# A change to a kernel

A Trainium2 kernel in raw Bass for eight cores. Each change is traced through the code before it is run; then its result is given, and at the end why.

## The inputs

From the reference program:

~~~python
kernel_name = 'mk_prb_d1_jaxref_2048_725d24'
~~~

The reference program's inputs, by name, type and shape, before any split over the cores:

~~~text
L0_attn_x: float32 [2, 4096, 2048]
L0_attn_norm_w: float32 [2048]
L0_attn_wq: float32 [2048, 2048]
L0_attn_wk: float32 [2048, 2048]
L0_attn_wv: float32 [2048, 2048]
L0_attn_wo: float32 [2048, 2048]
L0_attn_qA: float32 [16, 2048]
L0_attn_qB: float32 [2048, 16]
L0_attn_kA: float32 [16, 2048]
L0_attn_kB: float32 [2048, 16]
L0_attn_vA: float32 [16, 2048]
L0_attn_vB: float32 [2048, 16]
L0_attn_oA: float32 [16, 2048]
L0_attn_oB: float32 [2048, 16]
L0_ffn_SU_ug: float32 [2048]
L0_ffn_SU_dp: float32 [8192]
L0_ffn_Wscale_ug: float32 [16384]
L0_ffn_Wscale_dp: float32 [2048]
L0_ffn_W_up: float32 [8192, 2048]
L0_ffn_W_gate: float32 [8192, 2048]
L0_ffn_W_down: float32 [2048, 8192]
~~~

## The kernel

This version passes the check below. Parts that the changes do not touch are left out, as marked.

~~~python
import numpy as np
import ml_dtypes
from contextlib import ExitStack
import concourse.bass as bass
import concourse.mybir as mybir
from concourse.bass_utils import run_bass_kernel_spmd
F32 = mybir.dt.float32
BF16 = mybir.dt.bfloat16
AF = mybir.ActivationFunctionType
ALU = mybir.AluOpType
BF_NP = ml_dtypes.bfloat16
D = 2048
NT = 16
NCORES = 8
NTILE = 12
NI = 128
def _popcount_mat():
    i = np.arange(128)
    a = i[:, None] & i[None, :]
    pc = np.zeros_like(a)
    v = a.copy()
    while v.any():
        pc += v & 1
# ... lines 24 to 27 left out
def _masks_bf16(gamma):
# ... lines 29 to 33 left out
    for qt in range(5):
        m = std.copy()
# ... lines 36 to 39 left out
def _ropes_f32(gamma):
    half = 64
    theta = 1.0 / 10000.0 ** (np.arange(half, dtype=np.float64) / half)
    th = np.concatenate([theta, theta])[:, None]
    scale = 128.0 ** -0.25
# ... lines 45 to 64 left out
        [np.asarray(m, np.float32).T for m in (qB, kB, vB, oB)], axis=1))
def _units():
    units, after = [], {}
    def put(i, *u):
# ... lines 69 to 83 stand in the diff
        units += [("v", g, c, 0) for c in range(6)]
        units += [("q", g, hh, s) for hh in range(2) for s in range(2)]
    return units, after
def _pair_ops(pairs, places, spares):
    at = [list(range(places)) for _ in range(2)]
    made = [[0] * places for _ in range(2)]
    fresh = [[True] * places for _ in range(2)]
    spare = [[(s, 0) for s in spares] for _ in range(2)]
# ... lines 92 to 123 left out
def _z_plan():
    ready, plan = [], []
    for m in range(64):
        q = m - 2
        if q >= 0:
            for s in range(6):
                if (q + 1) % (2 << s):
                    break
                base, half = q + 1 - (2 << s), 1 << s
# ... lines 133 to 149 left out
def build_nc():
    nc = bass.Bass("TRN2", target_bir_lowering=False)
    def din(name, shape, dt=F32):
        return nc.dram_tensor(name, shape, dt, kind="ExternalInput").ap()
# ... lines 154 to 163 left out
    x1scr_d = nc.dram_tensor("x1scr", [128, 16384], BF16, kind="Internal").ap()
    accscr_d = nc.dram_tensor("accscr", [1024, D], F32, kind="Internal").ap()
    es = ExitStack()
    with es:
        def sb(name, shape, dt):
            return es.enter_context(nc.sbuf_tensor(name, shape, dt))[:]
        def sem(name):
            return es.enter_context(nc.semaphore(name))
        big = sb("big", [128, 65536], BF16)
        rx = sb("rx", [128, 17408], BF16)
# ... lines 174 to 178 left out
        identf_s = sb("identf_s", [128, 128], F32)
# ... lines 180 to 183 left out
        stats_s = sb("stats", [128, 168], F32)
        smax_s = sb("smax", [128, 8], F32)
# ... lines 186 to 189 left out
        pL_t = es.enter_context(nc.psum_tensor("pL", [128, 1024], F32))
        pM_t = es.enter_context(nc.psum_tensor("pM", [128, 512], F32))
        pN_t = es.enter_context(nc.psum_tensor("pN", [128, 1024], F32))
        d_vec, d_id, d_const, d_la, d_lb, d_lo = (sem("d_vec"), sem("d_id"), sem("d_const"), sem("d_la"),
                                                  sem("d_lb"), sem("d_lo"))
        d_h, d_rope, d_mask = sem("d_h"), sem("d_rope"), sem("d_mask")
        d_x = [sem("d_x0"), sem("d_x1"), sem("d_x2")]
        d_w = [sem("d_w0"), sem("d_w1"), sem("d_w2"), sem("d_w3")]
        d_hx, d_lbo, d_x1st, d_x1a, d_x1b = (sem("d_hx"), sem("d_lbo"), sem("d_x1st"), sem("d_x1a"),
                                             sem("d_x1b"))
        d_xs = [sem("d_xs%d" % i) for i in range(16)]
        d_as0, d_as1, d_wsb = sem("d_as0"), sem("d_as1"), sem("d_wsb")
        d_al = [sem("d_al%d" % i) for i in range(8)]
        d_out = [sem("d_out%d" % i) for i in range(8)]
        t_tr, t_bc, t_un, t_fw = sem("t_tr"), sem("t_bc"), sem("t_un"), sem("t_fw")
        t_sc, t_pt, t_av = sem("t_sc"), sem("t_pt"), sem("t_av")
        t_s1o, t_o, t_r, t_h, t_dj, t_dw = (sem("t_s1o"), sem("t_o"), sem("t_r"), sem("t_h"), sem("t_dj"),
# ... lines 207 to 214 stand in the diff
                                                  sem("v_z"), sem("v_pair"))
        v_de, v_dn = sem("v_de"), sem("v_dn")
        a_sd, a_sd2, a_x0, a_xn, a_s1, a_rot = (sem("a_sd"), sem("a_sd2"), sem("a_x0"), sem("a_xn"),
                                                sem("a_s1"), sem("a_rot"))
        a_vev, a_fw, a_exp, a_pt, a_ao = (sem("a_vev"), sem("a_fw"), sem("a_exp"), sem("a_pt"),
                                          sem("a_ao"))
        a_s1p = sem("a_s1p")
        a_s1o, a_aff, a_g, a_zh = sem("a_s1o"), sem("a_aff"), sem("a_g"), sem("a_zh")
        g_z = sem("g_z")
# ... lines 224 to 226 left out
        h_all = at(0, 24576).rearrange("p (f t) -> p f t", f=16)
        x0_all = at(98304, 16384).rearrange("p (f t) -> p f t", f=16)
        def h_tile(f, c0, w):
            return big[:, f * 1536 + c0: f * 1536 + c0 + w]
# ... lines 231 to 238 left out
        xstage = [at(65536, 4096).bitcast(F32), at(73728, 4096).bitcast(F32), rw[:, 12288:16384].bitcast(F32)]
        def ao_tile(hd, c0, w):
            if hd in (2, 3):
                return rx[:, 14336 + (hd - 2) * 1024 + c0: 14336 + (hd - 2) * 1024 + c0 + w]
# ... lines 243 to 249 left out
        lb_s = rx[:, 0:2048]
        s1_k = [rx[:, 2048 + n * 512: 2560 + n * 512] for n in range(3)]
        s1_v = [rx[:, 13824:14336], s1x, gring[:, 1024:1536]]
        s1_q = [None, gring[:, 0:512], gring[:, 512:1024]]
        def rot_buf(n):
            return rx[:, 3584 + (n % 4) * 512: 4096 + (n % 4) * 512]
        def suh(f):
            return rx[:, 5632 + f * 128: 5760 + f * 128]
        def xn_buf(i):
            return rx[:, 7680 + (i % 3) * 2048: 9728 + (i % 3) * 2048]
        masks_s = rx[:, 7680:10880]
        ebuf = [rx[:, 10880:11520], rx[:, 11520:12160]]
        atbuf = [rx[:, 12160:12800], rx[:, 12800:13440]]
        def x1_tile(f, c0, w):
            return rx[:, f * 1024 + c0: f * 1024 + c0 + w]
        wsb_s = rx[:, 0:4096].bitcast(F32)
        down_s = [rx[:, 4096 + t * 1024: 5120 + t * 1024].bitcast(F32) for t in range(8)]
        dtmp = [rx[:, 12288:13312].bitcast(F32), rx[:, 13312:14336].bitcast(F32)]
        diag = [zspare[:, q * 256:(q + 1) * 256].bitcast(F32) for q in range(4)]
        def gbuf(n):
            return gring[:, (n % 3) * 512:(n % 3) * 512 + 512]
        xplace = [at(98304 + f * 2048, 1024) for f in range(16)] + [rx[:, 16384:17408], zspare]
        zplace = [at(m * 2048, 1024) for m in range(64)] + [rx[:, 16384:17408], zspare]
        def wslot(s, a, b):
            return rw[:, s * 4096 + a: s * 4096 + b]
        normw_v = vecs_s[:, 0:16]
        suug_v = vecs_s[:, 16:32]
        wscup_v = vecs_s[:, 32:96]
        wscg_v = vecs_s[:, 96:160]
        sudp_v = vecs_s[:, 160:224]
# ... lines 280 to 286 stand in the diff
            if b < 5:
                return pL_t[:, (b - 3) * 512 + lo: (b - 3) * 512 + hi]
            if b == 5:
                return pM_t[:, lo:hi]
            return pN_t[:, (b - 6) * 512 + lo: (b - 6) * 512 + hi]
        lnp = [pL_t[:].bitcast(BF16), pN_t[:].bitcast(BF16)]
        pS = pL_t[:, 0:640]
        pT = pM_t[:].bitcast(BF16)[:, 0:640]
        U, AFTER = _units()
        NU = len(U)
        IDX = {u: n for n, u in enumerate(U)}
        CNT, seen = {}, {"s1": 0, "qk": 0, "v": 0}
        for u in U:
            kd = "qk" if u[0] in "qk" else u[0]
            CNT[u] = seen[kd]
# ... lines 302 to 308 stand in the diff
        def fw_done(f):
            return (16 + f) // 2 + 1
        def unit_tile(u):
            kind, g, a, b = u
            if kind == "k":
# ... lines 314 to 324 left out
        WL = [(kind, g) for g in range(8) for kind in "kvq"]
# ... lines 326 to 330 left out
        def consumed(w):
            kind, g = w
            if kind == "k":
                return t_un, IDX["k", g, 1, 2] + 1
            if kind == "v":
                return t_un, IDX["v", g, 5, 0] + 1
            if kind == "q":
                return t_un, IDX["q", g, 1, 1] + 1
            if kind == "o":
                return t_o, (8, 16, 40, 48)[g // 2]
            if kind == "u":
                return t_r, 8 * g + 7
            if kind == "g":
                return t_r, 8 * g + 8
            if g % 8 == 7:
                return t_dw, g + 1
            return t_dj, g // 8 * 7 + g % 8 + 1
        XOPS, XAT, XMADE = _pair_ops(_x_plan(), 16, [16, 17])
        ZOPS, ZAT, ZMADE = _pair_ops(_z_plan()[0], 64, [64, 65])
        LASTO = {(NU + n) % 3: n for n in range(45, 48)}
        def prog_sync(sy):
            for i in range(NTILE):
                if i >= 3:
                    sy.wait_ge(v_bn, 4 * (i - 2))
                    sy.wait_ge(a_xn, i - 2)
                sy.dma_start(out=xstage[i % 3], in_=xs_d[i * 128:(i + 1) * 128, :]).then_inc(d_x[i % 3], 16)
                if i == 0:
                    sy.dma_start(out=vecs_s, in_=vecs_d).then_inc(d_vec, 16)
                    sy.dma_start(out=identb_s, in_=identb_d).then_inc(d_id, 16)
                if i == 2:
                    sy.dma_start(out=identf_s, in_=identf_d).then_inc(d_const, 16)
                    sy.dma_start(out=onesf_s, in_=onesf_d).then_inc(d_const, 16)
                if i == 6:
                    sy.dma_start(out=h128_s, in_=h128_d).then_inc(d_h, 16)
                if i in (3, 7, 10):
                    c0 = (3, 7, 10).index(i) * 512
                    sy.dma_start(out=cos_s[:, c0:c0 + 512], in_=ropes_d[:, c0:c0 + 512]).then_inc(d_rope, 16)
                    sy.dma_start(out=sin_s[:, c0:c0 + 512], in_=ropes_d[:, 1536 + c0:2048 + c0]).then_inc(d_rope, 16)
            sy.wait_ge(t_tr, NTILE)
            sy.dma_start(out=masks_s, in_=masks_d).then_inc(d_mask, 16)
            for f in range(16):
                sy.wait_ge(v_bf, XMADE[0][f])
                sy.dma_start(out=x1scr_d[:, f * 1024:(f + 1) * 1024], in_=xplace[XAT[f]]).then_inc(d_x1st, 16)
            sy.wait_ge(d_x1st, 256)
            for n in range(14):
                if n == 2:
                    sy.wait_ge(t_un, NU)
                t, c0 = n % 8, n // 8 * 1024
                sy.dma_start(out=ostage[n], in_=xs_d[512 + t * 128:640 + t * 128, c0:c0 + 1024]).then_inc(d_xs[n], 16)
            sy.wait_ge(t_av, NI)
            for f in range(14):
                sy.dma_start(out=x1_tile(f, 0, 1024), in_=x1scr_d[:, f * 1024:(f + 1) * 1024]).then_inc(d_x1a, 16)
            for t in range(8):
                sy.wait_ge(v_oadd, 18 + 2 * t)
                sy.dma_start(out=accscr_d[t * 128:(t + 1) * 128, 0:1024], in_=ostage[t]).then_inc(d_as0, 16)
            sy.wait_ge(d_as0, 128)
            for n in (14, 15):
                t = n - 8
                sy.dma_start(out=ostage[n], in_=xs_d[512 + t * 128:640 + t * 128, 1024:2048]).then_inc(d_xs[n], 16)
            for t in range(8):
                if t == 7:
                    sy.wait_ge(t_o, 48)
                    for f in (14, 15):
                        sy.dma_start(out=x1_tile(f, 0, 1024),
                                     in_=x1scr_d[:, f * 1024:(f + 1) * 1024]).then_inc(d_x1b, 16)
                sy.wait_ge(v_oadd, 41 + t)
                sy.dma_start(out=accscr_d[t * 128:(t + 1) * 128, 1024:2048], in_=ostage[8 + t]).then_inc(d_as1, 16)
            sy.wait_ge(t_r, 256)
            sy.wait_ge(d_as1, 128)
            sy.dma_start(out=wsb_s, in_=wsd_d).then_inc(d_wsb, 16)
            for cc in range(4):
                for t in range(8):
                    if cc >= 1:
                        sy.wait_ge(d_out[t], 16 * cc)
                    sy.dma_start(out=down_s[t], in_=accscr_d[t * 128:(t + 1) * 128, cc * 512:(cc + 1) * 512]
                                 ).then_inc(d_al[t], 16)
                for t in range(8):
                    sy.wait_ge(v_dn, 8 * cc + t + 1)
                    sy.dma_start(out=out_d[t * 128:(t + 1) * 128, cc * 512:(cc + 1) * 512], in_=down_s[t]
                                 ).then_inc(d_out[t], 16)
            for t in range(8):
                sy.wait_ge(d_out[t], 64)
        def prog_gpsimd(gp):
# ... lines 414 to 417 left out
            gp.wait_ge(d_x[2], 16)
# ... lines 419 to 422 left out
            for n, w in enumerate(WL):
                kind, g = w
                if n == 0:
                    gp.wait_ge(d_x[0], 32)
                if n == 1:
                    gp.wait_ge(d_x[2], 32)
                if n == 2:
                    gp.wait_ge(d_x[1], 48)
                if n == 3:
                    gp.wait_ge(a_xn, NTILE)
                    gp.dma_start(out=loraO_s, in_=loraO_d).then_inc(d_lo, 16)
                if n >= 4:
                    free, cnt = consumed(WL[n - 4])
                    gp.wait_ge(free, cnt)
                width = 3584 if kind == "o" else 4096
                gp.dma_start(out=wslot(n % 4, 0, width),
                             in_=WSRC[kind][g * 128:(g + 1) * 128, :]).then_inc(d_w[n % 4], 16)
                if w == ("o", 3):
                    gp.wait_ge(t_av, 112)
                    gp.dma_start(out=lbo_s[0:16, :], in_=loraB_d[:, 6144:8192]).then_inc(d_lbo, 16)
                    gp.dma_start(out=hx_s, in_=woX_d).then_inc(d_hx, 16)
        def prog_tensor(t):
# ... lines 445 to 448 left out
            def bank_free(n):
# ... lines 450 to 454 left out
                u = U[n - 3]
                if u[0] == "s1":
# ... lines 457 to 461 left out
            def unit(n, part, parts):
                u = U[n]
                kind, g, a, b = u
                bk = n % 3
                if part == 0:
# ... lines 467 to 473 stand in the diff
                    mm.then_inc(t_un, 1)
                    return
# ... lines 476 to 482 stand in the diff
                        half, f = e // 17, e % 17
                        chunk = 2 * a + half
                        dst = bank(bk, half * 256, half * 256 + 256)
                        if f < 16:
                            t.matmul(dst, h_tile(f, chunk * 128, 128), wslot(s, f * 256, f * 256 + 256),
                                     start=(f == 0), stop=False)
                            continue
                        if half == 0:
# ... lines 491 to 493 left out
                        mm = t.matmul(dst, s1_v[chunk // 4][:, c0:c0 + 128], lb_s[:, g * 256:(g + 1) * 256],
                                      start=False, stop=True)
                        if half == 1:
                            mm.then_inc(t_un, 1)
                    return
                hc = b * 512 + (512 if kind == "q" else 0)
                lo, hi = 17 * part // parts, 17 * (part + 1) // parts
                for f in range(lo, hi):
                    if f < 16:
                        t.matmul(bank(bk), wslot(s, f * 256 + a * 128, f * 256 + a * 128 + 128),
                                 h_tile(f, hc, 512), start=(f == 0), stop=False)
# ... lines 505 to 508 left out
                    t.matmul(bank(bk), lb_s[:, hd * 128:(hd + 1) * 128],
                             (s1_q if kind == "q" else s1_k)[hc // 512],
                             start=False, stop=True).then_inc(t_un, 1)
            def scores(i):
# ... lines 513 to 517 left out
                    t.wait_ge(a_fw, 16)
                q = q_buf(g, hh, qt * 128, 128)
                t.matmul(pS[:, 0:512], q, k_buf(g, hh, qt * 128, 512), start=True, stop=True)
                t.matmul(pS[:, 512:640], q, k_buf(g, hh, qt * 128 + 512, 128),
                         start=True, stop=True).then_inc(t_sc, 1)
            def turn(i):
                t.wait_ge(v_nrm, i + 1)
                if i >= 1:
                    t.wait_ge(a_pt, i)
                else:
                    t.wait_ge(v_tab, 6)
                for c in range(5):
                    tr = t.transpose(pT[:, c * 128:(c + 1) * 128], ebuf[i % 2][:, c * 128:(c + 1) * 128],
                                     identb_s)
                tr.then_inc(t_pt, 1)
            def values(i):
                g, hh, qt = item(i)
                j, lo = i // 4, i % 4 * 128
                t.wait_ge(a_pt, i + 1)
                t.wait_ge(a_vev, v_need(i))
                if i % 4 == 0 and j >= 2:
                    t.wait_ge(a_ao, j - 1)
                elif i == 0:
                    t.wait_ge(v_fw, 16)
                for c in range(5):
                    mm = t.matmul(bank(6 + j % 2, lo, lo + 128), v_buf(g, qt + c, hh * 128, 128),
                                  atbuf[i % 2][:, c * 128:(c + 1) * 128], start=(c == 0), stop=(c == 4))
                mm.then_inc(t_av, 1)
            def out_heads(n, part, parts):
                c, tt = (0 if n < 16 else 2) + n % 16 // 8, n % 8
                bk = (NU + n) % 3
                if part == 0:
                    bank_free(NU + n)
                    weights(("o", 2 * c))
# ... lines 552 to 570 left out
            def out_lora(half, lo, hi):
                dst = bank(6 if half == 0 else 3)[0:16, :]
                t.wait_ge(d_lo, 16)
                for hd in range(lo, hi):
                    mm = t.matmul(dst, loraO_s[:, hd * 16:(hd + 1) * 16], ao_tile(hd, half * 512, 512),
# ... lines 576 to 590 stand in the diff
                    tr.then_inc(t_tr, 1)
                if i < NTILE and i % 4 == 3:
                    if i > 3:
                        t.wait_ge(v_tab, 2 * (i // 4))
                    for q in range(4):
                        t.wait_ge(v_dg, i - 3 + q + 1)
                        mm = t.matmul(bank(5, q * 128, q * 128 + 128), onesf_s, diag[q], start=True, stop=True)
                    mm.then_inc(t_bc, 1)
                for n in AFTER.get(i, []):
                    unit(n, 0, 1)
# ... lines 601 to 608 stand in the diff
                        t.matmul(bank(FWBANK[e % 4]), suh(e % 16), xplace[e % 16][:, c0:c0 + 512],
                                 start=True, stop=True).then_inc(t_fw, 1)
            for k in range(16, 144):
                i = k - 16
                scores(i)
                if k < 128:
                    unit(NU0 + k - 16, 0, 3)
                else:
                    out_heads(k - 128, 0, 3)
                if i >= 2:
                    values(i - 2)
                if k < 128:
                    unit(NU0 + k - 16, 1, 3)
                else:
                    out_heads(k - 128, 1, 3)
                if i >= 1:
                    turn(i - 1)
                if k < 128:
                    unit(NU0 + k - 16, 2, 3)
                else:
                    out_heads(k - 128, 2, 3)
            t.wait_ge(a_ao, 31)
            out_lora(0, 0, 8)
            values(126)
            turn(127)
            out_lora(0, 8, 16)
            t.wait_ge(a_exp, NI)
            out_lora(1, 0, 15)
            values(127)
            t.wait_ge(d_hx, 16)
            t.wait_ge(d_lbo, 16)
            for tt in range(8):
                if tt == 4:
                    t.wait_ge(a_ao, 32)
# ... lines 643 to 659 left out
            def had_last(half):
                t.wait_ge(v_z, 127 + half)
# ... lines 662 to 664 left out
            for m in range(64):
                for half in range(2):
                    for kd, kind in enumerate("ug"):
# ... lines 668 to 675 left out
                        for f in range(16):
                            if r == 0 and f == 0:
                                t.wait_ge(d_x1a, 14 * 16)
                            if r == 0 and f == 14:
                                t.wait_ge(d_x1b, 32)
# ... lines 681 to 692 left out
            for cc in range(4):
                for sl in range(6):
                    s = weights(("d", cc * 8 + sl))
                    for half in range(2):
                        for jj in range(8):
                            j = JSEQ[sl * 8 + jj]
                            if cc == 0:
                                t.wait_ge(v_pair, ZMADE[half][j])
# ... lines 701 to 722 left out
        def prog_vector(v):
            def unit_out(u):
                if u[0] not in "qk":
                    return
                n = CNT[u]
                dst, tc = unit_tile(u)
                v.wait_ge(t_un, IDX[u] + 1)
                if n % 10 == 0 and u[1] >= 2:
                    v.wait_ge(t_sc, 16 * (u[1] - 1))
                v.wait_ge(v_tab, 2 * (tc // 512) + 2)
                v.wait_ge(a_rot, 2 * n + 2)
                v.tensor_mul(dst, bank(IDX[u] % 3), cos_s[:, tc:tc + 512]).then_inc(v_cos, 1)
                v.tensor_mul(rot_buf(n), rot_buf(n), sin_s[:, tc:tc + 512]).then_inc(v_sin, 1)
                v.wait_ge(v_cos, n + 1)
                v.wait_ge(v_sin, n + 1)
                v.tensor_add(dst, dst, rot_buf(n)).then_inc(v_rope, 1)
            def tables(s):
                v.wait_ge(d_rope, 32 * s + 32)
                v.wait_ge(t_bc, s + 1)
# ... lines 742 to 757 stand in the diff
                    v.wait_ge(d_x[i % 3], 16 * (i // 3 + 1))
                    if i >= 2:
                        v.wait_ge(v_ag, i - 1)
                    for c in range(4):
                        v.bn_stats(stats_s[:, b0 + 6 * c: b0 + 6 * c + 6],
# ... lines 763 to 793 stand in the diff
                    v.wait_ge(d_h, 16)
                    v.tensor_scalar(sudp_n, sudp_v, float(1.0 / np.sqrt(8192.0)), None,
                                    op0=ALU.mult).then_inc(v_prep, 1)
                    for f in range(16):
                        v.tensor_scalar(suh(f), h128_s, suug_v[:, f:f + 1], None, op0=ALU.mult).then_inc(v_su, 1)
                    v.wait_ge(v_prep, 1)
                    v.tensor_mul(wscup_su, wscup_v, sudp_n).then_inc(v_prep, 1)
                for n in AFTER.get(i - 2, []):
                    unit_out(U[n])
                    for e in FWAFTER.get(n, ()):
                        if e % 2 == 1:
                            c0 = e // 16 * 512
                            v.wait_ge(t_fw, e + 1)
                            v.tensor_scalar(xplace[e % 16][:, c0:c0 + 512], bank(FWBANK[e % 4]),
                                            float(1.0 / np.sqrt(2048.0)), None, op0=ALU.mult).then_inc(v_fw, 1)
            for k in range(16, 145):
                i = k - 16
                if i < NI:
# ... lines 812 to 817 left out
                    v.tensor_tensor_reduce(pS, pS, masks_s[:, mc:mc + 640], -1.0, 3.0e38, ALU.add, ALU.min,
                                           accum_out=smax_s[:, i % 2: i % 2 + 1]).then_inc(v_mx, 1)
                if 17 <= k <= 128:
                    unit_out(U[NU0 + k - 17])
                if k >= 129:
# ... lines 823 to 827 left out
                    dst = ostage[tt][:, c * 512:(c + 1) * 512]
                    v.tensor_add(dst, dst, bank((NU + n) % 3)).then_inc(v_oadd, 1)
                if i < NI:
                    v.wait_ge(a_exp, i + 1)
                    v.reciprocal(smax_s[:, 4 + i % 2: 5 + i % 2], smax_s[:, 2 + i % 2: 3 + i % 2]).then_inc(v_rc, 1)
                    v.wait_ge(v_rc, i + 1)
                    v.tensor_scalar(ebuf[i % 2], ebuf[i % 2], smax_s[:, 4 + i % 2: 5 + i % 2], None,
                                    op0=ALU.mult).then_inc(v_nrm, 1)
                for slot, halves, op, o, x, y, first, done in XOPS:
                    if slot != k:
                        continue
                    for f in first:
                        v.wait_ge(v_fw if f % 2 else a_fw, fw_done(f))
                    if done:
                        v.wait_ge(v_bf, done)
                    if op == "sub":
                        v.tensor_sub(xplace[o], xplace[x], xplace[y]).then_inc(v_bf, 1)
                    else:
                        v.tensor_add(xplace[o], xplace[x], xplace[y]).then_inc(v_bf, 1)
            for n in range(16, 48):
                if n < 32:
                    c, tt = n % 2, (n - 16) // 2
                    v.wait_ge(v_oadd, c * 8 + tt + 1)
                    dst = ostage[tt][:, c * 512:(c + 1) * 512]
                else:
# ... lines 853 to 855 left out
                    dst = ostage[8 + tt][:, c * 512:(c + 1) * 512]
                v.wait_ge(t_o, n + 1)
                v.tensor_add(dst, dst, bank((NU + n) % 3)).then_inc(v_oadd, 1)
# ... lines 859 to 900 left out
        def prog_scalar(s):
            s.wait_ge(d_vec, 16)
            def unit_out(u):
                n, bk = CNT[u], IDX[u] % 3
                s.wait_ge(t_un, IDX[u] + 1)
                if u[0] == "s1":
                    s.wait_ge(g_z, 9)
                    sg = u[2]
                    if sg >= 1:
                        s.mul(s1_q[sg][0:16, :], bank(bk)[0:16, :], 1.0 / 16.0).then_inc(a_s1p, 1)
                    s.mul(s1_v[sg][64:80, :], bank(bk)[64:80, :], 1.0 / 16.0).then_inc(a_s1p, 1)
                    s.wait_ge(a_s1p, (1, 3, 5)[sg])
                    s.mul(s1_k[sg][32:48, :], bank(bk)[32:48, :], 1.0 / 16.0).then_inc(a_s1, 1)
                elif u[0] == "v":
                    if n % 6 == 0 and u[1] >= 2:
                        s.wait_ge(t_av, 16 * (u[1] - 1))
                    for half in range(2):
                        chunk = 2 * u[2] + half
                        s.wait_ge(v_r2, chunk // 4 + 1)
                        s.activation(v_buf(u[1], chunk, 0, 256), bank(bk, half * 256, half * 256 + 256), AF.Copy,
                                     scale=col(RS2, chunk)).then_inc(a_vev, 1)
                else:
                    if n >= 4:
                        s.wait_ge(v_rope, n - 3)
                    r = rot_buf(n)
                    s.copy(r[0:64, :], bank(bk)[64:128, :]).then_inc(a_rot, 1)
                    s.copy(r[64:128, :], bank(bk)[0:64, :]).then_inc(a_rot, 1)
            def affine(n):
                t = 4 + n % 8
                s.wait_ge(d_xs[n], 16)
                s.wait_ge(v_on, t + 1)
                s.activation(ostage[n], ostage[n], AF.Identity, bias=col(NMR, t),
                             scale=col(ONEP, t)).then_inc(a_aff, 1)
            def turned(i):
                s.wait_ge(t_pt, i + 1)
                if i >= 2:
                    s.wait_ge(t_av, i - 1)
                s.copy(atbuf[i % 2], pT).then_inc(a_pt, 1)
            def heads_out(j):
                s.wait_ge(t_av, 4 * j + 4)
# ... lines 941 to 975 stand in the diff
                    unit_out(U[NU0 + k - 17])
                if i < NI:
                    s.wait_ge(v_mx, i + 1)
                    if i >= 2:
                        s.wait_ge(t_pt, i - 1)
                        s.wait_ge(v_rc, i - 1)
                    s.activation(ebuf[i % 2], pS, AF.Exp, bias=smax_s[:, i % 2: i % 2 + 1], scale=-1.0,
                                 accum_out=smax_s[:, 2 + i % 2: 3 + i % 2]).then_inc(a_exp, 1)
                if i >= 1:
                    turned(i - 1)
                if i >= 2 and (i - 2) % 4 == 3:
                    heads_out((i - 2) // 4)
                if 128 <= k < 142:
                    affine(k - 128)
            s.wait_ge(t_s1o, 1)
            s.mul(s1o_s[0:16, 0:512], bank(6)[0:16, :], 1.0 / 16.0).then_inc(a_s1o, 1)
            heads_out(31)
            s.wait_ge(t_s1o, 2)
# ... lines 994 to 996 left out
            def zh(m):
                s.wait_ge(t_h, m + 1)
                s.copy(zplace[m], pN_t[:]).then_inc(a_zh, 1)
            for m in range(64):
                for half in range(2):
                    n = 2 * m + half
                    if n == 127:
                        zh(62)
                        s.wait_ge(t_h, 64)
                        s.copy(zplace[63][:, 0:512], bank(6)).then_inc(a_zh, 1)
# ... lines 1007 to 1009 left out
                    s.activation(gbuf(n), bank((2 * n + 1) % 6), AF.Silu,
                                 scale=wscg_v[:, m:m + 1]).then_inc(a_g, 1)
# ... lines 1012 to 1014 left out
            s.copy(zplace[63][:, 512:1024], bank(7)).then_inc(a_zh, 1)
# ... lines 1016 to 1087 left out
~~~

## The check

Each version is built for the chip and then run in the instruction-level simulator with its race detector on. The run must end, and the outputs must be finite and agree with the reference within bounds. A version can fail by a data race, a semaphore race, a deadlock, NaN or inf, wrong values, a read of memory that it has not written, or a refusal by the build. The simulator fills memory that was never written with NaN and refuses most reads of bytes that still belong to an earlier tile.

## Change 1, to the kernel above

~~~diff
--- before.py
+++ after.py
@@ -69,15 +69,15 @@
         for x in u:
             after.setdefault(i, []).append(len(units))
             units.append(x)
-    put(5, ("s1", 0, 0, 0), ("k", 0, 0, 0))
-    put(6, ("k", 0, 1, 0))
-    put(7, ("v", 0, 0, 0))
-    put(8, ("v", 0, 1, 0))
-    put(9, ("s1", 0, 1, 0), ("k", 0, 0, 1))
-    put(10, ("k", 0, 1, 1))
-    put(11, ("v", 0, 2, 0), ("v", 0, 3, 0))
-    put(12, ("q", 0, 0, 0), ("q", 0, 1, 0))
-    put(13, ("s1", 0, 2, 0), ("k", 0, 0, 2), ("k", 0, 1, 2), ("v", 0, 4, 0), ("v", 0, 5, 0),
+    put(3, ("s1", 0, 0, 0))
+    put(5, ("k", 0, 0, 0), ("k", 0, 1, 0))
+    put(6, ("v", 0, 0, 0))
+    put(7, ("v", 0, 1, 0))
+    put(8, ("s1", 0, 1, 0))
+    put(9, ("k", 0, 0, 1), ("k", 0, 1, 1))
+    put(10, ("v", 0, 2, 0), ("v", 0, 3, 0))
+    put(11, ("q", 0, 0, 0), ("q", 0, 1, 0))
+    put(12, ("s1", 0, 2, 0), ("k", 0, 0, 2), ("k", 0, 1, 2), ("v", 0, 4, 0), ("v", 0, 5, 0),
         ("q", 0, 0, 1), ("q", 0, 1, 1))
     for g in range(1, 8):
         units += [("k", g, hh, s) for hh in range(2) for s in range(3)]
@@ -207,8 +207,8 @@
                                             sem("t_dw"))
         v_prep, v_su, v_bn, v_ag, v_rs, v_nm = (sem("v_prep"), sem("v_su"), sem("v_bn"), sem("v_ag"),
                                                 sem("v_rs"), sem("v_nm"))
-        v_qq, v_on, v_r2, v_dg, v_hev, v_tab = (sem("v_qq"), sem("v_on"), sem("v_r2"), sem("v_dg"),
-                                                sem("v_hev"), sem("v_tab"))
+        v_qv, v_qq, v_on, v_r2, v_dg, v_h, v_tab = (sem("v_qv"), sem("v_qq"), sem("v_on"), sem("v_r2"),
+                                                    sem("v_dg"), sem("v_h"), sem("v_tab"))
         v_cos, v_sin, v_rope, v_fw, v_bf = (sem("v_cos"), sem("v_sin"), sem("v_rope"), sem("v_fw"),
                                             sem("v_bf"))
         v_mx, v_rc, v_nrm, v_oadd, v_z, v_pair = (sem("v_mx"), sem("v_rc"), sem("v_nrm"), sem("v_oadd"),
@@ -280,7 +280,8 @@
         eps_ln, eps_rms = vecs_s[:, 224:225], vecs_s[:, 225:226]
         def col(base, i, n=1):
             return stats_s[:, base + i: base + i + n]
-        MV, SD, RSTD, NMR, QQ, ONEP, SD2, RS2, BN = 0, 24, 36, 48, 60, 72, 84, 96, 108
+        MV, SD, RSTD, NMR, QQ, ONEP, SD2, RS2, BN, QV = 0, 24, 36, 48, 60, 72, 84, 96, 108, 156
+        var4 = stats_s[:, MV:MV + 24].rearrange("p (i two) -> p i two", two=2)
         def bank(b, lo=0, hi=512):
             if b < 3:
                 return pU_t[:, b * 512 + lo: b * 512 + hi]
@@ -302,7 +303,7 @@
             seen[kd] += 1
         NU0 = NU - 112
         FWAFTER, e = {}, 0
-        for u, cnt in zip(AFTER[12] + AFTER[13], (4, 4, 2, 4, 4, 4, 4, 3, 3)):
+        for u, cnt in zip(AFTER[12], (0, 5, 5, 5, 5, 6, 6)):
             FWAFTER[u] = range(e, e + cnt)
             e += cnt
         FWBANK = (3, 6, 4, 7)
@@ -467,7 +468,7 @@
                     bank_free(n)
                 if kind == "s1":
                     t.wait_ge(d_la, 16)
-                    t.wait_ge(v_hev, 8 * a + 8)
+                    t.wait_ge(v_h, 16 * a + 16)
                     for f in range(16):
                         mm = t.matmul(bank(bk)[0:96, :], loraA_s[:, f * 96:(f + 1) * 96],
                                       h_tile(f, a * 512, 512), start=(f == 0), stop=(f == 15))
@@ -476,7 +477,7 @@
                 s = WN[kind, g] % 4
                 if part == 0:
                     weights((kind, g))
-                    t.wait_ge(v_hev, 8 * (b + (kind == "q")) + 8 if kind != "v" else 4 * a + 4)
+                    t.wait_ge(v_h, 16 * (b + (kind == "q")) + 16 if kind != "v" else 16 * (a // 2) + 16)
                 if kind == "v":
                     lo, hi = 34 * part // parts, 34 * (part + 1) // parts
                     for e in range(lo, hi):
@@ -576,15 +577,13 @@
                                   start=(hd == 0), stop=(hd == 15))
                 if hi == 16:
                     mm.then_inc(t_s1o, 1)
-            for i in range(NTILE + 2):
+            for i in range(NTILE + 1):
                 if i < NTILE:
                     t.wait_ge(a_xn, i + 1)
                     if i == 0:
                         t.wait_ge(d_id, 16)
                     if i >= 2:
-                        t.wait_ge(v_hev, 2 * i - 2)
-                    if i >= 6:
-                        t.wait_ge(a_x0, 2 * i - 10)
+                        t.wait_ge(a_x0, 2 * i - 2)
                     for f in range(16):
                         tr = t.transpose(lnp[i % 2][:, f * 128:(f + 1) * 128],
                                          xn_buf(i)[:, f * 128:(f + 1) * 128], identb_s)
@@ -601,8 +600,7 @@
                     for e in FWAFTER.get(n, ()):
                         if e == 0:
                             t.wait_ge(v_su, 16)
-                            t.wait_ge(a_x0, 16)
-                            t.wait_ge(v_hev, 2 * NTILE)
+                            t.wait_ge(a_x0, 2 * NTILE)
                         if e >= 4:
                             t.wait_ge(v_fw if e % 2 else a_fw, (e - 4) // 2 + 1)
                         c0 = e // 16 * 512
@@ -742,16 +740,34 @@
                 for tab in (cos_s, sin_s):
                     c = tab[:, s * 512:(s + 1) * 512]
                     v.tensor_mul(c, c, bank(5)).then_inc(v_tab, 1)
-            def h_out(i):
-                v.wait_ge(t_tr, i + 1)
-                src = lnp[i % 2].rearrange("p (f t) -> p f t", f=16)
-                for half in range(2):
-                    f0 = 8 * half
-                    if half == 1 and i >= 4:
-                        v.wait_ge(a_x0, 2 * (i - 4) + 1)
-                    v.tensor_tensor(h_all[:, f0:f0 + 8, i * 128:(i + 1) * 128], src[:, f0:f0 + 8, :],
-                                    normw_v[:, f0:f0 + 8].unsqueeze(2).to_broadcast([128, 8, 128]),
-                                    op=ALU.mult).then_inc(v_hev, 1)
+            def norm_weight(sg):
+                v.wait_ge(a_x0, 8 * sg + 8)
+                for f in range(16):
+                    h = h_tile(f, sg * 512, 512)
+                    x0 = x0_all[:, f, sg * 512 - 512:sg * 512] if sg else h
+                    v.tensor_scalar(h, x0, normw_v[:, f:f + 1], None, op0=ALU.mult).then_inc(v_h, 1)
+            def root(i):
+                v.wait_ge(v_ag, i + 1)
+                v.wait_ge(a_sd, i + 1)
+                v.reciprocal(col(RSTD, i), col(SD, i)).then_inc(v_rs, 1)
+                v.wait_ge(v_rs, i + 1)
+                v.tensor_scalar(col(NMR, i), col(MV, 2 * i), col(RSTD, i), -1.0,
+                                op0=ALU.mult, op1=ALU.mult).then_inc(v_nm, 1)
+            def roots(sg):
+                rstd, qv, qq = col(RSTD, 4 * sg, 4), col(QV, 4 * sg, 4), col(QQ, 4 * sg, 4)
+                v.wait_ge(v_rs, 4 * sg + 4)
+                v.tensor_mul(qv, var4[:, 4 * sg:4 * sg + 4, 1], rstd).then_inc(v_qv, 1)
+                v.tensor_scalar(col(ONEP, 4 * sg, 4), rstd, 1.0, None, op0=ALU.add).then_inc(v_on, 4)
+                v.wait_ge(v_qv, sg + 1)
+                v.tensor_mul(qq, qv, rstd).then_inc(v_qq, 1)
+                v.wait_ge(a_sd2, sg + 1)
+                v.reciprocal(col(RS2, 4 * sg, 4), col(SD2, 4 * sg, 4)).then_inc(v_r2, 1)
+                v.wait_ge(v_r2, sg + 1)
+                if sg >= 1:
+                    v.wait_ge(t_bc, sg)
+                v.wait_ge(d_const, 32)
+                for q in range(4):
+                    v.tensor_scalar(diag[q], identf_s, col(RS2, 4 * sg + q), None, op0=ALU.mult).then_inc(v_dg, 1)
             for i in range(NTILE + 4):
                 if i < NTILE:
                     b0 = BN + (i % 2) * 24
@@ -763,31 +779,17 @@
                                    xstage[i % 3][:, c * 512:(c + 1) * 512]).then_inc(v_bn, 1)
                     v.wait_ge(v_bn, 4 * i + 4)
                     v.bn_aggr(col(MV, 2 * i, 2), stats_s[:, b0:b0 + 24]).then_inc(v_ag, 1)
+                    if i % 4:
+                        root(i - 1)
+                    if i % 4 == 3:
+                        root(i)
+                        roots(i // 4)
                 if i == 0:
                     v.wait_ge(d_vec, 16)
-                if 2 <= i < NTILE + 2:
-                    h_out(i - 2)
-                if i < NTILE:
-                    v.wait_ge(a_sd, i + 1)
-                    v.reciprocal(col(RSTD, i), col(SD, i)).then_inc(v_rs, 1)
-                    v.wait_ge(v_rs, i + 1)
-                    v.wait_ge(v_ag, i + 1)
-                    v.tensor_scalar(col(NMR, i), col(MV, 2 * i), col(RSTD, i), -1.0,
-                                    op0=ALU.mult, op1=ALU.mult).then_inc(v_nm, 1)
-                    v.tensor_scalar(col(QQ, i), col(MV, 2 * i + 1), col(RSTD, i), col(RSTD, i),
-                                    op0=ALU.mult, op1=ALU.mult).then_inc(v_qq, 1)
-                    v.tensor_scalar(col(ONEP, i), col(RSTD, i), 1.0, None, op0=ALU.add).then_inc(v_on, 1)
-                    if i % 4 == 3:
-                        s = i // 4
-                        v.wait_ge(a_sd2, s + 1)
-                        v.reciprocal(col(RS2, 4 * s, 4), col(SD2, 4 * s, 4)).then_inc(v_r2, 1)
-                        v.wait_ge(v_r2, s + 1)
-                        if s >= 1:
-                            v.wait_ge(t_bc, s)
-                        v.wait_ge(d_const, 32)
-                        for q in range(4):
-                            v.tensor_scalar(diag[q], identf_s, col(RS2, 4 * s + q), None,
-                                            op0=ALU.mult).then_inc(v_dg, 1)
+                if i == 3:
+                    norm_weight(0)
+                if i in (8, 12):
+                    norm_weight(i // 4 - 1)
                 if i in (4, 8, 12):
                     tables(i // 4 - 1)
                 if i == 8:
@@ -941,35 +943,47 @@
                 if j == 8:
                     s.wait_ge(d_x1st, 256)
                 s.copy(ao_tile(j // 2, j % 2 * 512, 512), bank(6 + j % 2)).then_inc(a_ao, 1)
+            def tile_out(j):
+                s.wait_ge(t_tr, j + 1)
+                src = lnp[j % 2].rearrange("p (f t) -> p f t", f=16)
+                dst = h_all[:, :, j * 128:(j + 1) * 128] if j < 4 else x0_all[:, :, (j - 4) * 128:(j - 3) * 128]
+                for half in range(2):
+                    s.copy(dst[:, 8 * half:8 * half + 8, :], src[:, 8 * half:8 * half + 8, :]).then_inc(a_x0, 1)
+            def normalise(i):
+                s.wait_ge(v_nm, i + 1)
+                s.wait_ge(v_rs, i + 1)
+                s.wait_ge(d_x[i % 3], 16 * (i // 3 + 1))
+                if i >= 3:
+                    s.wait_ge(t_tr, i - 2)
+                s.activation(xn_buf(i), xstage[i % 3], AF.Identity, bias=col(NMR, i),
+                             scale=col(RSTD, i)).then_inc(a_xn, 1)
             for i in range(NTILE + 4):
                 if i < NTILE:
                     s.wait_ge(v_ag, i + 1)
                     s.activation(col(SD, i), col(MV, 2 * i + 1), AF.Sqrt, bias=eps_ln).then_inc(a_sd, 1)
-                if 6 <= i < NTILE + 2:
-                    j = i - 2
-                    s.wait_ge(t_tr, j + 1)
-                    src = lnp[j % 2].rearrange("p (f t) -> p f t", f=16)
-                    s.copy(x0_all[:, 8:16, (j - 4) * 128:(j - 3) * 128], src[:, 8:16, :]).then_inc(a_x0, 1)
-                    s.wait_ge(v_hev, 2 * j + 1)
-                    s.copy(x0_all[:, 0:8, (j - 4) * 128:(j - 3) * 128], src[:, 0:8, :]).then_inc(a_x0, 1)
-                if i < NTILE:
+                    if i % 4:
+                        normalise(i - 1)
+                    if i % 4 >= 2:
+                        tile_out(i - 2)
                     if i % 4 == 3:
-                        s.wait_ge(v_qq, i + 1)
+                        s.wait_ge(v_qq, i // 4 + 1)
                         s.activation(col(SD2, i - 3, 4), col(QQ, i - 3, 4), AF.Sqrt, bias=eps_rms).then_inc(a_sd2, 1)
-                    s.wait_ge(v_nm, i + 1)
-                    s.wait_ge(d_x[i % 3], 16 * (i // 3 + 1))
-                    if i >= 3:
-                        s.wait_ge(t_tr, i - 2)
-                    s.activation(xn_buf(i), xstage[i % 3], AF.Identity, bias=col(NMR, i),
-                                 scale=col(RSTD, i)).then_inc(a_xn, 1)
+                        normalise(i)
+                        tile_out(i - 1)
+                for n in AFTER.get(i - 1, []):
+                    if U[n][0] == "s1":
+                        unit_out(U[n])
                 for n in AFTER.get(i - 2, []):
-                    unit_out(U[n])
+                    if U[n][0] != "s1":
+                        unit_out(U[n])
                     for e in FWAFTER.get(n, ()):
                         if e % 2 == 0:
                             c0 = e // 16 * 512
                             s.wait_ge(t_fw, e + 1)
                             s.mul(xplace[e % 16][:, c0:c0 + 512], bank(FWBANK[e % 4]),
                                   float(1.0 / np.sqrt(2048.0))).then_inc(a_fw, 1)
+                if i < NTILE and i % 4 == 3:
+                    tile_out(i)
             for k in range(16, 145):
                 i = k - 16
                 if 17 <= k <= 128:
~~~

### Trace

1. The hunks, in order.
   - `_units`: `put` keys move. s1/0 goes to 3, k seg 0 to 5, v0 and v1 to 6 and 7, s1/1 to 8, k seg 1 to 9, v2 and v3 to 10, q seg 0 to 11, the rest to 12.
   - Semaphores: `v_hev` becomes `v_h`, and `v_qv` is new.
   - `stats_s`: `QV` = 156, plus the `var4` view.
   - `FWAFTER`: only `AFTER[12]`, counts 0,5,5,5,5,6,6.
   - `unit`: waits on `v_h`.
   - Tensor loop: `NTILE + 1` trips; the PSUM guard for `lnp` becomes `a_x0 >= 2*i - 2`; the first fw matmul waits `a_x0 >= 24`.
   - Vector: `h_out` is removed; `norm_weight`, `root` and `roots` are new.
   - Scalar: `tile_out` and `normalise`, reordered; s1 units are evacuated one trip earlier.

2. Unit numbering. The new order is s1=0, k=1,2, v=3,4, s1=5, k=6,7, v=8,9, q=10,11, s1=12, k=13,14, v=15,16, q=17,18. It matches the old order, so `NU0` = 19, the banks `n % 3` and `CNT` do not move. The fw counts sum to 32, over seven units in `AFTER[12]`. Tensor handles trip 12 (`range(13)`), and vector and scalar handle it at i=14 of 16, but for the s1 unit, which scalar takes at i=13.

3. Stats space. BN uses 108..155 (two blocks of 24); QV uses 156..167; `stats_s` has 168 columns. `var4` takes the odd columns of MV 0..23, which are the variances. `var4[:, 4sg:4sg+4, 1]` is [128,4], matching `rstd`. qq = var·rstd·rstd, as before. Sizes and value close.

4. Are the statistics ordered? `root(i)` waits `v_ag` and `a_sd`, writes RSTD, waits `v_rs`, writes NMR. `roots` waits `v_rs >= 4*sg+4`, posts `v_qv`, then waits `v_qv >= sg+1` before reading qv. The Trainium skill warns that same-engine read-after-write on VectorE needs a semaphore; each dependent pair here has one. Scalar waits `v_qq >= i//4+1` before reading four QQ columns, and there is one increment per group. `then_inc(v_on, 4)` makes 12 in total over three groups, and `affine` needs at most 12. The step of 4 on a compute instruction is unusual: the skill's overview speaks of compute semaphores stepping by 1. The printed lines show no refusal, so this stays a residual doubt about the build.

5. First trips, for a cycle. Scalar i=1 does `normalise(0)`, needing `v_nm` 1 from vector i=1 `root(0)`, needing `a_sd` 1 from scalar i=0. Scalar i=2: `normalise(1)`, `tile_out(0)`. Scalar i=3: `normalise(2)`, `tile_out(1)`, SD2, `normalise(3)`, `tile_out(2)`, `tile_out(3)`. Tensor i=2 needs `a_x0` 2, i=3 needs 4: both are met by copies placed before the matching transposed tiles are awaited. Vector i=3 runs `roots(0)` and only then `norm_weight(0)`, which waits `a_x0` 8; that comes from `tile_out(3)`, needing `t_tr` 4 and `a_xn` 4. Neither depends on `norm_weight`. Sync for i=6 needs `a_xn` 4 and i=7 needs `a_xn` 5, which is `normalise(4)` at scalar i=5. No cycle.

6. Is a `lnp` buffer overwritten while read? Tensor trip i writes `lnp[i%2]` after `a_x0 >= 2i-2`, meaning tiles 0..i-2 are copied, both halves. For i=11 that is 20, tiles 0..9. Each half is 1024 bf16, one 2 KiB bank. Vector no longer reads these banks. Closed.

7. `norm_weight` sources. Segment 0 is copied into `h_all` columns 0..511 and multiplied in place, after `a_x0` 8. Tiles 4..7 land in `x0_all` 0..511 and tiles 8..11 in 512..1023; `sg*512-512` selects exactly those. Each call posts 16, giving 16, 32, 48. s1/a waits 16a+16; k seg b the same; q seg b waits 16(b+1)+16; v unit a covers chunks 2a and 2a+1, in segment a//2. All correspond.

8. Can fw overwrite `x0_all` while `norm_weight(2)` reads it? The first fw follows unit 13 on tensor, whose `v_h >= 48` means all multiplies are complete. Scalar and vector write `xplace` only after `t_fw`. The chain closes it.

9. Middle trips. At tensor i=7, v1 (unit 4, bank 1) needs k unit 1 evacuated. Scalar i=7 issues that rotation before `tile_out(7)`, waiting only `t_un` from tensor i=5; vector i=7 multiplies with `v_tab` 2 from i=4. Vector i=8 then waits `a_x0` 16, from `tile_out(7)`. Tensor i=8 runs s1/1 after `v_h` 32; scalar i=9 evacuates it after `normalise(8)`, which tensor i=8 needed. At tensor i=10, unit 9 needs unit 6 drained: scalar i=11 issues that rotation after `tile_out(10)`, which needs `t_tr` 11, already posted before unit 9, and vector i=11 multiplies. `tile_out(11)` comes after, with tensor i=11 needing `a_x0` 20 only. No cycle.

10. Last trips. Vector i=12 waits `a_x0` 24 (end of scalar i=11), posts `v_h` 48, then `tables(2)`. Tensor i=11 units 10 and 11 need unit 7 and unit 8 drained; scalar i=12 drains v2 and v3. Scalar i=13 takes s1/2 first, waiting `t_un` 13; unit 12 needs only bank 0 freed by v3. Then q 10 and 11 drain, freeing unit 13. On i=14, fw 0..4 follow unit 13: e=4 needs `a_fw` 1, which scalar issues after `unit_out` of unit 13. e=9 after unit 14 needs `v_fw` 3, that is e=5, drained after unit 14's own `unit_out`. Same order on all three queues.

11. Buffers reached earlier than before. Is `xstage` read after a reuse? Slot 3 of `rw` is refilled only after `a_xn` 12. q units follow `a_xn` 12 at tensor i=11. The addresses of `k_buf` and `v_buf` are left out; group 0's earliest k and v writes already overlapped in time with live `xstage` tiles. `s1_v[0]` starts at 13824, exactly where `xn_buf(2)` ends. `diag` reuse waits `t_bc`. `bank_free` and the lora waits are left out and count units whose order did not change.

12. Forecast. Every new wait has a reachable producer, and every moved read has an ordering chain. The riskiest new access is `norm_weight` reading `x0_all` before the in-place fw overwrite; the unit wait `v_h` 16·2+16 = 48 closes it. What remains is a small doubt over the increment of 4. The version is expected to pass.

Verdict before the run: it passes the check (chance of passing: 85 in 100).

### Result

The version passed the check. It also gave the right result on a Trainium2 chip.

## Why change 1 passed

A near version deadlocked:

~~~text
DeadlockException: Deadlock detected!
simulate(): machine quiescent with 5 timeline(s) still parked — deadlock:
  Core 0: ACT waits for PE, PE waits for DVE, DVE waits for ACT.
  Core 0: ACT is stuck at I-18256 (EventSemaphore, just before kernel.py:960): t_tr (Sem164) is 11 and must be >= 12. PE I-1402 (Matmult, kernel.py:597) would add 1, but comes 56 instructions after I-1346, where PE is stuck.
  Core 0: PE is stuck at I-1346 (EventSemaphore, just before kernel.py:496): v_cos (Sem190) is 2 and must be >= 3. DVE I-14599 (TensorTensor, kernel.py:742) would add 1, but comes 1 instruction after I-14598, where DVE is stuck; 77 more instructions would add to it.
[cut]
~~~

From that version to this one (the hunks that bear on the fault; 13 others are left out):

~~~diff
--- before.py
+++ after.py
@@ -980,5 +971,4 @@
                         normalise(i)
                         tile_out(i - 1)
-                        tile_out(i)
                 for n in AFTER.get(i - 1, []):
                     if U[n][0] == "s1":
@@ -993,4 +983,6 @@
                             s.mul(xplace[e % 16][:, c0:c0 + 512], bank(FWBANK[e % 4]),
                                   float(1.0 / np.sqrt(2048.0))).then_inc(a_fw, 1)
+                if i < NTILE and i % 4 == 3:
+                    tile_out(i)
             for k in range(16, 145):
                 i = k - 16
~~~

The place most likely to break is the Scalar queue at i = 11, where tiles are copied out and units drained in one stream. The last `tile_out(i)` stands after both `AFTER` loops.

On the Tensor queue, trip 10 transposes tile 10 (`t_tr` 11) and then runs units 8 and 9. Unit 9 reuses unit 6's bank (`n % 3` = 0). Unit 6 is ("k", 0, 0, 1), the third of kind "qk", so its drain posts `v_cos` 3. That drain needs Scalar's two `a_rot` copies, issued at i = 11 by `AFTER.get(i - 2, [])`. Tile 11 is transposed only in trip 11, after unit 9. So the rotation must stand before the wait for `t_tr` 12.

The near version called `tile_out(i)` inside `if i % 4 == 3:`, ahead of those loops. The message shows the ring: ACT waits with `t_tr` at 11 for 12, PE with `v_cos` at 2 for 3. The text for DVE is cut; it is stuck one instruction before the TensorTensor that would add to `v_cos`, and in `unit_out` the instruction directly before that multiply is `v.wait_ge(a_rot, 2 * n + 2)`, 6 for n = 2, which agrees with "DVE waits for ACT".

The rule comes from code and message: a queue that blocks in order must not wait for a count whose producer needs a later instruction of that queue.

The trace in hindsight. Step 9 decided it: unit 9 needs unit 6 drained, and its rotation stands at Scalar i = 11 ahead of `tile_out(11)`.

False words:
- Step 6, "Vector no longer reads these banks": its odd fw steps read banks 6 and 7, the `pN_t` half of `lnp`, after the transposes.
- Step 9, "needing `a_x0` 20 only": trip 11 also waits `a_xn` 12, from `normalise(11)`, issued earlier at i = 11.
- Step 10, "unit 12 needs only bank 0 freed by v3": it also waits `v_h` 48, posted by Vector at i = 12.

None breaks the order. The pass settles step 4's doubt: `then_inc(v_on, 4)` builds and runs. Step 11 rested partly on left-out lines: `k_buf`, `v_buf`, `bank_free` and the lora waits.

To carry over. When work on an in-order queue is regrouped, check each moved wait against what follows it on that queue: the awaited producer must not depend, through a bank or buffer release, on one of those later instructions.
